# A change to a kernel

A Trainium2 kernel in raw Bass. Each change is traced through the code before it is run; then its result is given, and at the end why.

## The inputs

The reference program's inputs, by name, type and shape:

~~~text
L0_attn_x: float32 [4, 1024, 256]
L0_attn_Wq_down: float32 [256, 1024]
L0_attn_Wk_down: float32 [256, 1024]
L0_attn_Wv_down: float32 [256, 1024]
L0_attn_Wq_up_c: float32 [64, 8]
L0_attn_Wq_up_e: float32 [64, 8]
L0_attn_Wk_up_c: float32 [64, 8]
L0_attn_Wk_up_e: float32 [64, 8]
L0_attn_Wv_up: float32 [64, 16]
L0_attn_Wc: float32 [256, 256]
L0_ffn_gate_weight: float32 [8, 256]
L0_ffn_gate_up_proj: float32 [8, 512, 256]
L0_ffn_down_proj: float32 [8, 256, 256]
L0_ffn_similarity_matrix: float32 [8, 8]
~~~

## The kernel

This version passes the check below. Parts that the changes do not touch are left out, as marked.

~~~python
from contextlib import ExitStack
import numpy as np
import concourse.bass as bass
import concourse.mybir as mybir
F32 = mybir.dt.float32
F32R = mybir.dt.float32r
BF16 = mybir.dt.bfloat16
I32 = mybir.dt.int32
U32 = mybir.dt.uint32
ALU = mybir.AluOpType
ACT = mybir.ActivationFunctionType
AX = mybir.AxisListType
P = 128
# ... lines 14 to 16 left out
class Shapes:
    def __init__(self, x, gate_up, H=16):
        self.B, self.T, self.C = x.shape
        self.N = self.B * self.T
        self.NT = self.N // P
        self.E, f2, _ = gate_up.shape
        self.F = f2 // 2
        self.K = 2
        self.NB = -(-(self.K * self.N // P + self.E - 1) // 4) * 4
        self.CC = self.C // P
        self.Y0 = -(-self.NB * P // self.N) * self.N
        self.H = H
        self.DH = self.C // H
        assert self.C == 256 and self.F == 256 and self.NT % 8 == 0 and self.NB <= P
class Seq:
    def __init__(self, engine, sem):
        self.engine, self.sem, self.n = engine, sem, 0
    def then(self, instruction):
# ... lines 35 to 41 stand in the diff
    ng, nd = CC * 2 * F, CC * C
# ... lines 43 to 52 stand in the diff
        std, rstd, shift = (sb(n, [P, NT]) for n in ("std", "rstd", "shift"))
        middle = sb("middle", [P, CC, E])
        oh = sb("oh", [P, NT, 2, E], BF16)
# ... lines 56 to 62 left out
        lo, hi = sb("lo", [P, NT, 2]), sb("hi", [P, NT, 2])
        begin, begun = xT[0][:, 0, :].rearrange("p (t k e) -> p t k e", k=2, e=E), sb("begun", [P, NT, 2])
# ... lines 65 to 81 left out
        gate_in, sim_in = sem("gate_in"), sem("sim_in")
        x_in = [sem(f"x_in{j}") for j in range(5)] if x_d is not None else None
        xn_out = [sem(f"xn_out{j}") for j in range(RX)]
        w_in = [sem(f"w_in{j}") for j in range(2)]
        whi_done, wlo_done = sem("whi_done"), sem("wlo_done")
        stat_done, var_done, std_done, rs_done, xn_done = (
            sem(n) for n in ("stat_done", "var_done", "std_done", "rs_done", "xn_done"))
        turned, xt_done, scored, lgt_done, lg_done, lg_read = (
            sem(n) for n in ("turned", "xt_done", "scored", "lgt_done", "lg_done", "lg_read"))
        counted, ranked, placed, gap_done, odds_done, summed, centred = (
            sem(n) for n in ("counted", "ranked", "placed", "gap_done", "odds_done", "summed", "centred"))
        lo_made, hi_made, p_made, used, dvs = (sem(n) for n in ("lo_made", "hi_made", "p_made", "used", "dvs"))
# ... lines 94 to 100 left out
        def parts(e):
# ... lines 102 to 106 left out
        def piece(h):
            return h if h < 2 else h // 2 + 1
        with nc.Block(f"{name}_gate") as block:
            @block.sync
            def _(sp):
                def weights(e):
                    if e >= 2:
                        sp.wait_ge(wlo_done, 3 * (e - 1))
                    for part, src in ((slice(0, ng), gu_d), (slice(ng, None), dn_d)):
                        sp.dma_start(stage[e % 2][:, part].rearrange("p (c f) -> p c f", c=CC),
                                     src[e, :, :].rearrange("(c p) f -> p c f", p=P)).then_inc(w_in[e % 2], 16)
                def load(j):
                    at = slice(W * j, W * j + W) if j < 2 else slice(G * (j - 1), G * j)
                    sp.dma_start(X[:, at, :], x_t[:, at, :]).then_inc(x_in[j], 16)
                def store(h):
                    sp.wait_ge(xn_done, W * (h + 1))
                    sp.dma_start(xn_t[:, W * h:W * h + W, :], XN[h % RX][:, :, :]).then_inc(xn_out[h % RX], 16)
                sp.dma_start(gate_w[:, :, :], gate_d.rearrange("(c p) e -> p c e", p=P)).then_inc(gate_in, 16)
# ... lines 125 to 137 left out
            def _(pe):
# ... lines 139 to 205 left out
            def _(act):
# ... lines 207 to 249 left out
            def _(pool):
                for e in range(E):
                    for n, (src, (h, l)) in enumerate(parts(e)):
                        pool.wait_ge(whi_done, 3 * e + n + 1)
                        pool.tensor_tensor(l, src, h.bitcast(F32), ALU.subtract).then_inc(wlo_done, 1)
            @block.vector
            def _(dve):
# ... lines 257 to 398 left out
                T(dve.tensor_reduce(be_f[:, :], started[:, :, :], AX.X, ALU.add))
                T(dve.tensor_copy(block_expert[:, :], be_f[:, :]))
                dve.wait_ge(odds_done, 1)
                T(dve.tensor_scalar(weigh[:, :], odds[:, :], 1.0, None, ALU.add))
# ... lines 403 to 409 stand in the diff
        sb = lambda n, s, d=F32: ctx.enter_context(nc.sbuf_tensor(f"{name}_{n}", s, d))
        held = []
        def sem(n):
            held.append(nc.alloc_semaphore(f"{name}_{n}"))
            return held[-1]
        slot_u = sb("slot_u", [P, NB, 2], U32)
        block_expert = sb("block_expert", [P, NB], I32)
        R = 4
        x_turned, xhi_done, xlo_done, gu_done, silu_done, h_done, h_turned, hhi_done, hlo_done, y_done, y_copied = (
# ... lines 419 to 425 stand in the diff
            sem1 = lambda n: c1.enter_context(nc.semaphore(f"{name}_{n}"))
            xg = [sb1(f"xg{j}", [P, C]) for j in range(R)]
            y = [sb1(f"y{j}", [P, C]) for j in range(R)]
            x_hi, x_lo, h_hi, h_lo = ([sb1(f"{n}{j}", [P, CC, P], F32R) for j in range(2)]
                                      for n in ("x_hi", "x_lo", "h_hi", "h_lo"))
            act_g, h = ([sb1(f"{n}{j}", [P, F]) for j in range(2)] for n in ("act_g", "h"))
            psX, psH = ([ps1(f"{n}{j}", [P, 4, P])[:, 0:CC, :] for j in range(2)] for n in ("psX", "psH"))
            psG, psY = ([ps1(f"{n}{j}", [P, 512]) for j in range(2)] for n in ("psG", "psY"))
# ... lines 434 to 439 stand in the diff
                        if b >= R:
                            pool.wait_ge(x_turned, b - R + 1)
                        pool.indirect_dma_start(xg[b % R][:, :], None, xn_d[:, :],
                                                bass.IndirectOffsetOnAxis(ap=slot_u[:, b, 0:1], axis=0)
                                                ).then_inc(gathered[b % R], 16)
                    def scatter(b):
                        pool.wait_ge(y_copied, b + 1)
                        pool.indirect_dma_start(ys_d[:, :], bass.IndirectOffsetOnAxis(ap=slot_u[:, b, 1:2], axis=0),
                                                y[b % R][:, :], None).then_inc(stored[b % R], 16)
                    for b in range(R):
                        gather(b)
                    for b in range(NB + 2):
                        if b + R < NB:
                            gather(b + R)
                        if b >= 2:
                            scatter(b - 2)
                    for j in range(R):
                        pool.wait_ge(stored[j], 16 * (NB // R))
                @block.tensor
                def _(pe):
# ... lines 460 to 506 left out
                def _(act):
# ... lines 508 to 512 left out
                    for b in range(NB + 2):
# ... lines 514 to 518 left out
                        if b >= 2:
# ... lines 520 to 522 left out
                            act.activation(y[(b - 2) % R][:, :], psY[b % 2][:, 0:C], ACT.Copy).then_inc(y_copied, 1)
# ... lines 524 to 526 left out
                @block.vector
                def _(dve):
                    def low_x(b):
# ... lines 530 to 535 stand in the diff
                        if b < NB:
                            dve.wait_ge(silu_done, b + 1)
                            dve.tensor_tensor(h[b % 2][:, :], act_g[b % 2][:, :], psG[b % 2][:, F:2 * F], ALU.mult
                                              ).then_inc(h_done, 1)
                        if b + 2 < NB:
                            low_x(b + 2)
                        if 1 <= b <= NB:
                            dve.wait_ge(hhi_done, b)
                            dve.tensor_tensor(flat(h_lo[(b - 1) % 2]), flat(psH[(b - 1) % 2]),
                                              flat(h_hi[(b - 1) % 2]).bitcast(F32), ALU.subtract).then_inc(hlo_done, 1)
        if out_d is None:
            return held
        with ExitStack() as c1:
            sb1 = lambda n, s, d=F32: c1.enter_context(nc.sbuf_tensor(f"{name}_{n}", s, d))
            sem1 = lambda n: c1.enter_context(nc.semaphore(f"{name}_{n}"))
            R, W = 3, 4
# ... lines 552 to 558 left out
            block = c1.enter_context(nc.Block(f"{name}_combine"))
            @block.vector
            def _(dve):
                for t in range(NT):
                    g, j, a = t // W, t // W % R, t % W
                    row = X[:, t, :]
                    if a == 0:
                        dve.wait_ge(got[j], 32 * (g // R + 1))
                    dve.scalar_tensor_tensor(half[t % 2][:, :], yg[0][j][:, a, :], weight[:, 0, t:t + 1], row,
                                             ALU.mult, ALU.add).then_inc(half_done, 1)
                    dve.wait_ge(half_done, t + 1)
                    dve.scalar_tensor_tensor(row, yg[1][j][:, a, :], weight[:, 1, t:t + 1], half[t % 2][:, :],
                                             ALU.mult, ALU.add).then_inc(o_done, 1)
            @block.sync
            def _(sp):
                def fetch(g):
                    if g >= R:
                        sp.wait_ge(o_done, W * (g - R + 1))
                    for k in range(2):
                        sp.dma_start(yg[k][g % R][:, :, :], y_t[k, :, W * g:W * g + W, :]).then_inc(got[g % R], 16)
                for g in range(R):
                    fetch(g)
                for g in range(NG):
                    sp.wait_ge(o_done, W * g + W)
                    sp.dma_start(out_t[:, W * g:W * g + W, :], X[:, W * g:W * g + W, :]).then_inc(out_done, 16)
                    if g + R < NG:
# ... lines 585 to 596 stand in the diff
        self.low = sb("mask_low", [P, 2, P], BF16)
        self.high = sb("mask_high", [P, 2, P // 2], BF16)
def three(e, out, hi, lo, wts):
    k = 0
    n = 3 * len(hi)
    for a, b in ((hi, wts[0]), (lo, wts[0]), (hi, wts[1])):
        for c in range(len(hi)):
# ... lines 604 to 622 stand in the diff
    assert PER == 4 and CC == 2
    with ExitStack() as ctx:
        sb = lambda n, s, d=F32: ctx.enter_context(nc.sbuf_tensor(f"p_{n}", s, d))
# ... lines 626 to 652 stand in the diff
                             "turned", "xhi_done", "xlo_done"))
        packed, p_read, chi_done, summed, ehi_done, elo_done, v_made, v_out = (
            sem(n) for n in ("packed", "p_read", "chi_done", "summed", "ehi_done", "elo_done", "v_made", "v_out"))
        stored = {k: [sem(f"stored_{k}{j}") for j in range(2)] for k in ALL}
        y_t = ys_d[sh.Y0:sh.Y0 + 2 * sh.N, :].rearrange("(k t p) c -> k p t c", k=2, p=P)
        FOLDS = [(w, c) for w in (1, 0, 2) for c in range(CC)]
        def fold(n):
            w, c = FOLDS[n]
            src = fold_ps[w][c][:, 0:C]
            if w == 2:
                return src, 1.0, [k[:, c, 2 * C:3 * C] for k in w_eff]
            base = BASE[("qc", "kc")[w]] * P
            return (src.rearrange("p (g k d) -> p k g d", g=H, k=2), made.scale if w == 0 else 1.0,
                    [k[:, c, base:base + 2 * P].rearrange("p (k g d) -> p k g d", k=2, g=H) for k in w_eff])
        nc.clear_and_free_semaphores(held)
        with nc.Block("project") as block:
            @block.sync
            def _(sp):
# ... lines 671 to 675 left out
                def store(k, g):
                    j, b, at = g % 2, g // 2, (g % 2) * HALF
                    D = KD if k[0] == "k" else QD
                    for part, tile in enumerate((hi, lo)):
                        row = part * DH + (DH // 2 if k[1] == "e" else 0)
# ... lines 681 to 698 stand in the diff
                for g in range(NG):
                    sp.wait_ge(p_read, NP * g + 3)
                    store("kc", g)
                    sp.wait_ge(elo_done, 2 * g + 1)
                    store("ke", g)
                    sp.wait_ge(p_read, NP * g + 6)
# ... lines 705 to 709 left out
                for k in ALL:
# ... lines 711 to 713 left out
            def _(pe):
# ... lines 715 to 739 left out
                pe.wait_ge(up_in, 16 * 2 * 5)
                for w, c in FOLDS:
                    if c == 0:
                        pe.wait_ge(down_in[w], 16)
# ... lines 744 to 761 left out
            def _(act):
# ... lines 763 to 842 left out
            def _(dve):
# ... lines 844 to 880 left out
                def low_c(k, g):
# ... lines 882 to 884 left out
                    dve.tensor_tensor(lo[k][g % 2], psP[(NP * g + PACKS.index(k)) % 4][:, :],
                                      hi[k][g % 2].bitcast(F32), ALU.subtract).then_inc(p_read, 1)
# ... lines 887 to 904 left out
                dve.wait_ge(rope_in, 16)
# ... lines 906 to 917 left out
            def _(pool):
                def add(g):
                    pool.wait_ge(part_done, PER * (g + 1))
                    rows = X[:, PER * g:PER * g + PER, :]
                    pool.tensor_tensor(rows, rows, part0[g % 2][:, :, :], ALU.add).then_inc(xs_done, 1)
                def rotate(k, g):
                    n = ("ke", "qe").index(k)
                    pool.wait_ge(p_read, NP * g + PACKS.index(k) + 2)
# ... lines 926 to 928 left out
                    pool.wait_ge(summed, 2 * g + n + 1)
                    pool.wait_ge(ehi_done, 2 * g + n + 1)
                    if g >= 2:
# ... lines 932 to 938 stand in the diff
                pool.wait_ge(mask_made, 2)
                pool.wait_ge(ones, 1)
                Q = P // 2
                for g in range(2):
                    rows = slice(Q * g, Q * g + Q)
                    low, high = (lambda s, m=m: m[rows, s, :] for m in (made.low, made.high))
                    pool.affine_select(low(0), low(0), [[-1, P]], ALU.not_equal, 1.0, 0, 1).then_inc(mask_made, 1)
                    pool.affine_select(high(0), high(0), [[-1, Q]], ALU.is_ge, -BIG, 0, 1).then_inc(mask_made, 1)
                    pool.affine_select(low(1), low(1), [[-1, P]], ALU.not_equal, 1.0, Q - 1, 1).then_inc(mask_made, 1)
                    pool.affine_select(high(1), high(1), [[-1, Q]], ALU.is_gt, -BIG, 0, 1).then_inc(mask_made, 1)
                pool.wait_ge(mask_made, 10)
                for g in range(2):
                    rows = slice(Q * g, Q * g + Q)
                    top = made.low[rows, 1, 0:Q]
                    pool.affine_select(top, top, [[0, Q]], ALU.not_equal, 1.0, 0, 1).then_inc(mask_made, 1)
                pool.wait_ge(mask_made, 12)
# ... lines 955 to 957 left out
                for k, s in (("ke", "ks"), ("qe", "qs")):
                    for w in w_eff:
                        for c in range(CC):
                            src, out = (w[:, c, BASE[n] * P:(BASE[n] + 1) * P].rearrange("p (g two) -> p g two", two=2)
                                        for n in (k, s))
                            for way in range(2):
                                pool.tensor_copy(out[:, :, way], src[:, :, 1 - way]).then_inc(w_ready, 1)
# ... lines 965 to 971 left out
class Order:
# ... lines 973 to 981 left out
    def __init__(self, sh):
        self.G = sh.B * sh.H // 2
        self.n = self.PER * self.G
        assert sh.T == 2 * HALF and HALF == 4 * P
        assert sum(n for f in self.FILLS for _, _, n in f) == self.PER * HALF
        assert sum(self.span(*q)[1] for s in self.STEPS for q in s) == self.PER * HALF
        self.at_s, self.at_row, n = [], {}, 0
        for k in range(self.n):
            self.at_s.append(n)
            n += 2
            if k % self.PER == self.ACROSS and k // self.PER + 1 < self.G:
                self.at_row[k // self.PER + 1] = n
                n += 1
    def span(self, qh, kt):
        first = max(kt * P - qh * HALF, 0)
        return first, HALF - first
    def place(self, i, part):
# ... lines 999 to 1005 stand in the diff
    G, L, PER, at_s, at_row = order.G, order.LEAD, order.PER, order.at_s, order.at_row
    Q, K3, NM, NS, NP, NK, LAG = P // 2, 3 * DH, 2, 3, 5, 4, 3
    ident, mask_low, mask_high = consts["ident"], made.low, made.high
    with ExitStack() as ctx:
        sb = lambda n, s, d=F32: ctx.enter_context(nc.sbuf_tensor(f"h_{n}", s, d))
# ... lines 1011 to 1030 stand in the diff
        y_in = [sem(f"y_in{c}") for c in range(CC)]
        def masks(k):
            per = sum(1 for i in range(PER) if order.diagonal(i))
            return per * (k // PER) + sum(1 for i in range(k % PER + 1) if order.diagonal(i))
        with nc.Block("heads") as block:
            @block.sync
            def _(sp):
                def load(p):
                    r = p % NK
                    if p >= NK:
                        sp.wait_ge(s_filled, at_s[PER * (p - NK) + PER - 1] + 2)
                    for h in range(2):
                        k, q = (tile[r][64 * h:64 * h + K3, :].bitcast(F32) for tile in (KT, QT))
                        sp.dma_start(k[0:DH, :], KD[2 * p + h, 0:DH, :]).then_inc(loaded[r], 16)
                        sp.dma_start(k[DH:K3, :], KD[2 * p + h, :, :]).then_inc(loaded[r], 16)
                        sp.dma_start(q[0:2 * DH, :], QD[2 * p + h, :, :]).then_inc(loaded[r], 16)
                        sp.dma_start(q[2 * DH:K3, :], QD[2 * p + h, 0:DH, :]).then_inc(loaded[r], 16)
                def move(p):
                    if p == 0:
                        sp.wait_ge(row_done, 1)
                    else:
                        sp.wait_ge(s_read, at_row[p] + 1)
# ... lines 1053 to 1055 left out
                def store(p):
                    sp.wait_ge(o_read, p + 1)
# ... lines 1058 to 1062 left out
                def denominators(b):
                    for r in range(2):
                        sp.wait_ge(o_out[r], 64 * (PR // 2) * (b + 1))
                    sp.dma_start(den[:, :], OD[b * H:(b + 1) * H, DH, :].rearrange("h (s t) -> h s t", t=P)).then_inc(den_in, 16)
                def results(b, c):
                    if b >= 1:
                        sp.wait_ge(y_done, 8 * (b - 1) + 4 * (c + 1))
                    sp.dma_start(raw[:, c, :], OD[b * H + PR * c:b * H + PR * (c + 1), 0:DH, :]).then_inc(y_in[c], 16)
                def keep(b):
                    sp.wait_ge(rec_done, b + 1)
                    sp.dma_start(RD[b * H:(b + 1) * H, :].rearrange("h (s t) -> h s t", t=P), rec[:, :]).then_inc(rec_out, 16)
                def spread(b, c):
# ... lines 1075 to 1086 stand in the diff
                        store(p - 1)
                    if p + 1 < G:
                        move(p + 1)
# ... lines 1090 to 1107 left out
            def _(pe):
# ... lines 1109 to 1114 left out
                def most(k):
                    p, i = k // PER, k % PER
                    r, out = p % NK, psM[k % NM]
                    if i == 0:
                        pe.wait_ge(loaded[r], 128 * (p // NK + 1))
                    if k >= NM:
                        pe.wait_ge(m_read, k - NM + 1)
# ... lines 1122 to 1132 left out
                    m.then_inc(m_filled, 1)
                def score(k):
# ... lines 1135 to 1138 left out
                    for n, (qh, kt) in enumerate(order.STEPS[i]):
                        first, width = order.span(qh, kt)
                        at = order.place(i, n)
                        for h in range(2):
                            x = at_s[k] + h
                            if n == 0 and x >= NS:
                                pe.wait_ge(s_read, x - NS + 1)
# ... lines 1146 to 1148 left out
                            if n == len(order.STEPS[i]) - 1:
                                m.then_inc(s_filled, 1)
                def across(p, out):
                    pe.wait_ge(least_done, p + 1)
                    return pe.matmul(out[0:16, 0:P], least[p % 2][:, :, :].rearrange("p h t -> p (h t)"), ident[:, :],
                                     start=True, stop=True)
                def values(k):
                    p, i = k // PER, k % PER
                    if i == 0 and p >= 1:
                        pe.wait_ge(o_read, p)
                    if order.diagonal(i):
                        pe.wait_ge(masked, masks(k))
                    else:
                        pe.wait_ge(s_read, at_s[k] + 2)
                    for step, n in order.VALUES[i]:
                        qh, kt = order.STEPS[step][n]
                        first, width = order.span(qh, kt)
                        at = order.place(step, n)
                        for h in range(2):
                            for z in range(2):
                                j = 2 * h + z
                                src = prob[(k - i + step) % NP][:, h, at:at + width]
# ... lines 1171 to 1174 left out
                    if i == PER - 1:
                        m.then_inc(pv_done, 1)
                pe.wait_ge(cleared, 1)
                for k in range(PER + NM):
                    most(k)
                across(0, psS[NS - 1]).then_inc(row_turned, 1)
                for k in range(PER + NM, L):
                    most(k)
                pe.wait_ge(row_done, 1)
                for k in range(order.n):
# ... lines 1185 to 1187 left out
                    if k % PER == order.ACROSS and k // PER + 1 < G:
                        x = at_row[k // PER + 1]
                        pe.wait_ge(s_read, x - NS + 1)
                        across(k // PER + 1, psS[x % NS]).then_inc(s_filled, 1)
# ... lines 1192 to 1196 left out
            def _(act):
# ... lines 1198 to 1201 left out
                def out(p):
                    act.wait_ge(pv_done, p + 1)
                    if p >= 2:
                        act.wait_ge(o_out[p % 2], 64 * (p // 2))
                    act.activation(OT[p % 2][:, :, :], psO[:, :, :], ACT.Copy).then_inc(o_read, 1)
                act.wait_ge(row_turned, 1)
                row_of(psS[NS - 1], 0).then_inc(row_done, 1)
                for k in range(order.n):
                    p, i = k // PER, k % PER
                    for h in range(2):
                        x = at_s[k] + h
                        act.wait_ge(s_filled, x + 1)
                        act.activation(prob[k % NP][:, h, :], psS[x % NS][:, :], ACT.Exp).then_inc(s_read, 1)
                    if i == order.ACROSS and p + 1 < G:
                        x = at_row[p + 1]
                        act.wait_ge(s_filled, x + 1)
                        row_of(psS[x % NS], p + 1).then_inc(s_read, 1)
# ... lines 1219 to 1221 left out
            def inverse(dve, b):
                dve.wait_ge(den_in, 16 * (b + 1))
                if b >= 1:
                    dve.wait_ge(rec_out, 16 * b)
# ... lines 1226 to 1231 stand in the diff
                    r = p % 2
                    dve.wait_ge(m_filled, k + 1)
                    at = 0
                    for qt, first, n in order.FILLS[i]:
                        out = least[r][:, :, qt] if qt < 4 else part[r][:, first // HALF, :, qt - 4]
                        m = dve.tensor_reduce(out, psM[k % NM][:, :, at:at + n], AX.X, ALU.max, negate=True)
                        at += n
                    m.then_inc(m_read, 1)
                    if i == PER - 1:
                        dve.wait_ge(m_read, k + 1)
                        dve.tensor_tensor(least[r][:, :, 4:8], part[r][:, 0, :, :], part[r][:, 1, :, :], ALU.min
                                          ).then_inc(least_done, 1)
                    if k % (PER * PR) == 3 * PER and p >= PR:
                        inverse(dve, p // PR - 1)
# ... lines 1246 to 1254 stand in the diff
                    at = slice(q * HALF + z * HALF // 2, q * HALF + (z + 1) * HALF // 2)
                    y = Y[:, b, c, q * HALF:(q + 1) * HALF].rearrange("p (t z c) -> p t z c", z=2, c=Q)[:, :, z, :]
                    split = lambda a: a[:, c, at].rearrange("p (t c) -> p t c", c=Q)
                    pool.tensor_tensor(y, split(raw), split(wide), ALU.mult).then_inc(y_done, 1)
                for k in range(order.n):
                    p, i = k // PER, k % PER
                    if p >= PR and p % PR in (5, 6) and 3 <= i < 7:
                        pool.wait_ge(s_read, at_s[k])
# ... lines 1263 to 1265 left out
                    pool.wait_ge(s_read, at_s[k] + 2)
                    for at in order.diagonal(i):
                        block = prob[k % NP][:, :, at:at + P]
                        m = pool.affine_select(block, block, [[0, 2], [1, P]], ALU.is_ge, 0.0, 0, -1)
                    m.then_inc(masked, 1)
# ... lines 1271 to 1274 left out
def output(nc, sh, X, Y, made):
    B, C, CC, T = sh.B, sh.C, sh.CC, sh.T
    NG = sh.N // HALF
    w_c = made.w_c
    with ExitStack() as ctx:
        sb = lambda n, s, d=F32: ctx.enter_context(nc.sbuf_tensor(f"o_{n}", s, d))
        sem = lambda n: ctx.enter_context(nc.semaphore(f"o_{n}"))
        y_hi, y_lo = ([sb(f"{n}{j}", [P, CC, HALF], F32R) for j in range(2)] for n in ("y_hi", "y_lo"))
        psW = [ctx.enter_context(nc.psum_tensor(f"o_psW{j}", [P, 2, C], F32)) for j in range(4)]
        yhi_done, ylo_done, summed, x_done = (sem(n) for n in ("yhi_done", "ylo_done", "summed", "x_done"))
        cols = lambda g: slice((g % 2) * HALF, (g % 2 + 1) * HALF)
        with nc.Block("output") as block:
            @block.scalar
            def _(act):
                for g in range(NG):
                    if g >= 2:
                        act.wait_ge(summed, 2 * (g - 1))
                    act.activation(y_hi[g % 2][:, :, :], Y[:, g // 2, :, cols(g)], ACT.Copy).then_inc(yhi_done, 1)
            @block.vector
            def _(dve):
                def low(g):
                    dve.wait_ge(yhi_done, g + 1)
                    dve.tensor_tensor(y_lo[g % 2][:, :, :], Y[:, g // 2, :, cols(g)], y_hi[g % 2][:, :, :].bitcast(F32),
                                      ALU.subtract).then_inc(ylo_done, 1)
                low(0)
                for g in range(NG):
                    if g + 1 < NG:
                        low(g + 1)
                    for u in range(2):
                        n = 2 * g + u
                        rows = X[:, 2 * n:2 * n + 2, :]
                        dve.wait_ge(summed, n + 1)
                        dve.tensor_tensor(rows, psW[n % 4][:, :, :], rows, ALU.add).then_inc(x_done, 1)
            @block.tensor
            def _(pe):
                for g in range(NG):
                    pe.wait_ge(ylo_done, g + 1)
                    for u in range(2):
                        n = 2 * g + u
                        if n >= 4:
                            pe.wait_ge(x_done, n - 3)
                        for a in range(2):
                            t = 2 * u + a
                            y = [[s[g % 2][:, c, t * P:(t + 1) * P] for c in range(CC)] for s in (y_hi, y_lo)]
                            w = [[w_c[s][:, c, :] for c in range(CC)] for s in range(2)]
                            m = three(pe, psW[n % 4][:, a, :], y[0], y[1], w)
                        m.then_inc(summed, 1)
def make_constants(nc, sh, ctx):
    NT, E, NB = sh.NT, sh.E, sh.NB
    sb = lambda n, s, d=F32: ctx.enter_context(nc.sbuf_tensor(n, s, d))
# ... lines 1325 to 1331 left out
    with nc.semaphore("made") as made, nc.Block("constants") as block:
        @block.gpsimd
        def _(pool):
            pool.memset(c["ident"][:, :], 0.0).then_inc(made, 1)
            pool.memset(c["ones"][:, :], 1.0).then_inc(made, 1)
            pool.memset(c["eps"][:, :], EPS)
            small = dict(allow_small_or_imprecise_dtypes=True)
            pool.iota(c["iota_e"][:, :], [[1, E]], 0, 0, **small)
            pool.iota(c["iota_e8"][:, :], [[1, E]], E, 0, **small)
            pool.iota(c["iota_b"][:, :], [[1, NB]], 0, 0, **small)
            pool.iota(c["slot_id"][:, :], [[P, NB]], 0, 1, **small)
            pool.iota(c["p_idx"][:, :], [[0, 1]], 0, 1, **small)
            pool.wait_ge(made, 2)
            pool.affine_select(c["ident"][:, :], c["ident"][:, :], [[-1, P]], ALU.not_equal, 1.0, 0, 1)
            pool.memset(c["ones_b"][:, :], 1.0).then_inc(made, 1)
            pool.iota(c["iota_fb"][:, :], [[1, P]], 0, 0, **small)
            pool.wait_ge(made, 3)
            pool.affine_select(c["upper_b"][:, :], c["ones_b"][:, :], [[1, P]], ALU.is_gt, 0.0, 0, -1)
    return c
def program(nc, sh, x, wq_down, wk_down, wv_down, ups, wc, gate, gate_up, down, sim, rope, out):
    dram = lambda n, s: nc.dram_tensor(n, s, F32).ap()
    xn, ys = dram("xn", [sh.N, sh.C]), dram("ys", [sh.Y0 + 2 * sh.N, sh.C])
# ... lines 1354 to 1368 stand in the diff
    freqs = np.arange(T, dtype=np.float32)[:, None] * inv[None, :]
    emb = np.concatenate((freqs, freqs), axis=-1)
    sign = np.where(np.arange(D) % 2 == 0, np.float32(-1), np.float32(1))
    tables = np.stack((np.cos(emb), np.sin(emb) * sign)).astype(np.float32)
    return np.tile(tables.transpose(0, 2, 1), (1, H, 1))
def kernel(**inputs):
# ... lines 1375 to 1378 left out
    sh = Shapes(x, a["ffn_gate_up_proj"])
    given = {
        "x": x.reshape(sh.N, sh.C),
# ... lines 1382 to 1392 left out
    ups = ((d["wq_up_c"], d["wq_up_e"]), (d["wk_up_c"], d["wk_up_e"]), (d["wv_up"],))
# ... lines 1394 to 1397 left out
~~~

## The check

Each version is built for the chip and then run in the instruction-level simulator with its race detector on. The run must end, and the outputs must be finite and agree with the reference within bounds. A version can fail by a data race, a semaphore race, a deadlock, NaN or inf, wrong values, a read of memory that it has not written, or a refusal by the build. The simulator fills memory that was never written with NaN and refuses most reads of bytes that still belong to an earlier tile. The race detector takes semaphore waits and drains, with what follows from them, as order. Queue order serves between TensorE's matmuls and transposes, except in the row-tile case below; on another engine it does not order a compute instruction's write after an earlier compute instruction's read, whatever the distance. It also counts as data races, when nothing orders them, two engines on one PSUM bank and 32-partition quadrant, reads included; two matmuls from different row tiles of one tiling mode into one bank and quadrant; and two Pool instructions in which different Q7 cores both read or both write the same 16 partitions, the cores being counted from each operand's start partition. A wait on an engine's compute instruction covers its earlier compute instructions. Most reads of SBUF or PSUM bytes last written under another tensor's name are refused, padding included.

## Change 1, to the kernel above

~~~diff
--- before.py
+++ after.py
@@ -35,7 +35,7 @@
         self.n += 1
         instruction.then_inc(self.sem, 1)
         self.engine.wait_ge(self.sem, self.n)
-def gate(nc, sh, name, sem, X, weight, x_d, gate_d, sim_d, gu_d, dn_d, xn_d, wgu, wdn, slot_u, block_expert, consts):
+def gate(nc, sh, name, sem, X, weight, x_d, gate_d, sim_d, gu_d, dn_d, xn_d, wgu, wdn, slot_u, block_expert, spare, consts):
     NT, E, C, F, CC, NB = sh.NT, sh.E, sh.C, sh.F, sh.CC, sh.NB
     W, G, RX = 4, 8, 3
     NH, NQ, CH = NT // W, NT // G, 2 * NT // 8
@@ -43,10 +43,15 @@
     with ExitStack() as ctx:
         sb = lambda n, s, d=F32: ctx.enter_context(nc.sbuf_tensor(f"{name}_{n}", s, d))
         ps = lambda n, s: ctx.enter_context(nc.psum_tensor(f"{name}_{n}", s, F32))
-        XN = [sb(f"XN{j}", [P, W, C]) for j in range(RX)]
-        xT = [sb(f"xT{j}", [P, CC, W * P]) for j in range(2)]
-        lgT = [sb(f"lgT{j}", [E, W * P]) for j in range(2)]
-        stage = [sb(f"stage{j}", [P, ng + nd]) for j in range(2)]
+        room = [0]
+        def part(width):
+            room[0] += width
+            return spare[:, room[0] - width:room[0]]
+        XN = [part(W * C).rearrange("p (t c) -> p t c", c=C) for j in range(RX)]
+        xT = [part(CC * W * P).rearrange("p (c n) -> p c n", c=CC) for j in range(2)]
+        lgT = [part(W * P)[0:E, :] for j in range(2)]
+        stage = [part(ng + nd) for j in range(2)]
+        assert room[0] <= SPARE
         gate_w = sb("gate", [P, CC, E])
         sim = sb("sim", [P, E, E])
         stats, mv = sb("stats", [P, NT, 6]), sb("mv", [P, NT, 2])
@@ -403,7 +408,7 @@
                 T(dve.reciprocal(weigh[:, :], weigh[:, :]))
                 T(dve.tensor_scalar(weight[:, 0, :], weigh[:, :], 0.5, None, ALU.mult))
                 T(dve.tensor_tensor(weight[:, 1, :], weight[:, 0, :], odds[:, :], ALU.mult))
-def moe(nc, sh, name, X, weight, x_d, out_d, gate_d, sim_d, gu_d, dn_d, xn_d, ys_d, wgu, wdn, consts, out_done):
+def moe(nc, sh, name, X, weight, x_d, out_d, gate_d, sim_d, gu_d, dn_d, xn_d, ys_d, wgu, wdn, consts, out_done, spare, early):
     NT, E, C, F, CC, NB = sh.NT, sh.E, sh.C, sh.F, sh.CC, sh.NB
     ctx = ExitStack()
     with ctx:
@@ -419,7 +424,7 @@
             sem(n) for n in ("x_turned", "xhi_done", "xlo_done", "gu_done", "silu_done", "h_done", "h_turned",
                              "hhi_done", "hlo_done", "y_done", "y_copied"))
         gathered, stored = ([sem(f"{n}{j}") for j in range(R)] for n in ("gathered", "stored"))
-        gate(nc, sh, name, sem, X, weight, x_d, gate_d, sim_d, gu_d, dn_d, xn_d, wgu, wdn, slot_u, block_expert, consts)
+        gate(nc, sh, name, sem, X, weight, x_d, gate_d, sim_d, gu_d, dn_d, xn_d, wgu, wdn, slot_u, block_expert, spare, consts)
         with ExitStack() as c1:
             sb1 = lambda n, s, d=F32: c1.enter_context(nc.sbuf_tensor(f"{name}_{n}", s, d))
             ps1 = lambda n, s, d=F32: c1.enter_context(nc.psum_tensor(f"{name}_{n}", s, d))
@@ -434,6 +439,10 @@
             flat = lambda t: t[:, :, :].rearrange("p c n -> p (c n)")
             assert NB % R == 0
             with nc.Block(f"{name}_experts") as block:
+                if early is not None:
+                    @block.sync
+                    def _(sp):
+                        early.load(sp)
                 @block.gpsimd
                 def _(pool):
                     def gather(b):
@@ -530,6 +539,8 @@
                         dve.wait_ge(xhi_done, b + 1)
                         dve.tensor_tensor(flat(x_lo[b % 2]), flat(psX[b % 2]), flat(x_hi[b % 2]).bitcast(F32), ALU.subtract
                                           ).then_inc(xlo_done, 1)
+                    if early is not None:
+                        early.clear(dve)
                     low_x(0)
                     low_x(1)
                     for b in range(NB + 2):
@@ -585,12 +596,12 @@
                         fetch(g + R)
                 sp.wait_ge(out_done, 16 * NG)
 HALF = 512
+SPARE = 9 * 1024
 PACKS = ("ke", "ks", "kc", "qe", "qs", "qc")
 BASE = {"kc": 0, "ke": 1, "qc": 2, "qe": 3, "ks": 6, "qs": 7}
 class AttentionWeights:
-    def __init__(self, nc, sh, ctx, w_d, up_d, wc_d, rope_d):
+    def __init__(self, nc, sh, ctx):
         sb = lambda n, s, d=F32: ctx.enter_context(nc.sbuf_tensor(f"a_{n}", s, d))
-        self.w_d, self.up_d, self.wc_d, self.rope_d = w_d, up_d, wc_d, rope_d
         self.scale = float(sh.DH) ** -0.5
         self.w_eff = [sb(f"w_eff{k}", [P, sh.CC, 4 * sh.C], F32R) for k in range(2)]
         self.w_c = [sb(f"w_c{k}", [P, sh.CC, sh.C], F32R) for k in range(2)]
@@ -604,19 +615,49 @@
             m = e.matmul(out, a[c], b[c], start=(k == 0), stop=(k == n - 1))
             k += 1
     return m
-def attention(nc, sh, X, weight, ys_d, w_d, up_d, wc_d, rope_d, consts, held):
+class Early:
+    def __init__(self, nc, sh, ctx, spare, w_d, up_d, wc_d, rope_d):
+        self.sh, self.w_d, self.up_d, self.wc_d, self.rope_d = sh, w_d, up_d, wc_d, rope_d
+        size = sh.H // 2 * sh.C
+        self.down = [spare[:, w * size:(w + 1) * size].rearrange("p (r c) -> p r c", c=sh.C) for w in range(3)]
+        at = 3 * size
+        self.up = spare[:, at:at + 6 * sh.DH].rearrange("p (w d) -> p w d", w=3)
+        at += 6 * sh.DH
+        self.wc = spare[:, at:at + sh.CC * sh.C].rearrange("p (c n) -> p c n", c=sh.CC)
+        at += sh.CC * sh.C
+        self.rope = spare[:, at:at + 2 * sh.T].rearrange("p (a t) -> p a t", a=2)
+        sem = lambda n: ctx.enter_context(nc.semaphore(f"early_{n}"))
+        self.up_clear, self.up_in, self.wc_in, self.rope_in = (sem(n) for n in ("up_clear", "up_in", "wc_in", "rope_in"))
+        self.down_in = [sem(f"down_in{w}") for w in range(3)]
+    def clear(self, dve):
+        dve.memset(self.up[:, :, :], 0.0).then_inc(self.up_clear, 1)
+    def load(self, sp):
+        DH = self.sh.DH
+        for w in (1, 0, 2):
+            sp.dma_start(self.down[w][:, :, :], self.w_d[w].rearrange("(r p) c -> p r c", p=P)).then_inc(self.down_in[w], 16)
+        sp.dma_start(self.rope[:, :, :], self.rope_d.rearrange("a p t -> p a t")).then_inc(self.rope_in, 16)
+        sp.dma_start(self.wc[:, :, :], self.wc_d.rearrange("(c p) n -> p c n", p=P)).then_inc(self.wc_in, 16)
+        sp.wait_ge(self.up_clear, 1)
+        for w in (1, 0, 2):
+            for h in range(2):
+                at = h * DH
+                for piece in self.up_d[w]:
+                    width = piece.shape[1]
+                    sp.dma_start(self.up[64 * h:64 * h + 64, w, at:at + width], piece).then_inc(self.up_in, 16)
+                    at += width
+def attention(nc, sh, X, weight, ys_d, early, spare, consts, held):
     with ExitStack() as ctx:
-        made = AttentionWeights(nc, sh, ctx, w_d, up_d, wc_d, rope_d)
+        made = AttentionWeights(nc, sh, ctx)
         VP = ctx.enter_context(nc.sbuf_tensor("a_VP", [P, sh.B, sh.T // P, sh.H, sh.DH + 1], F32))
         dram = lambda n, s: nc.dram_tensor(n, s, F32).ap()
         QD, KD = (dram(f"a_{n}", [sh.B * sh.H, 2 * sh.DH, sh.T]) for n in ("QD", "KD"))
         OD = dram("a_OD", [sh.B * sh.H, 32, sh.T])
         RD = dram("a_RD", [sh.B * sh.H, sh.T])
-        project(nc, sh, X, weight, ys_d, VP, QD, KD, made, consts, held)
+        project(nc, sh, X, weight, ys_d, VP, QD, KD, made, early, spare, consts, held)
         Y = ctx.enter_context(nc.sbuf_tensor("a_Y", [P, sh.B, sh.CC, sh.T], F32))
-        heads(nc, sh, VP, QD, KD, OD, RD, Y, made, consts)
+        heads(nc, sh, VP, QD, KD, OD, RD, Y, made, spare, consts)
         output(nc, sh, X, Y, made)
-def project(nc, sh, X, weight, ys_d, VP, QD, KD, made, consts, held):
+def project(nc, sh, X, weight, ys_d, VP, QD, KD, made, early, spare, consts, held):
     C, CC, H, DH, T, PR = sh.C, sh.CC, sh.H, sh.DH, sh.T, sh.H // 2
     NG, PER, NP, NF = sh.N // HALF, HALF // P, len(PACKS), 3
     ident, w_eff, w_c = consts["ident"], made.w_eff, made.w_c
@@ -626,27 +667,24 @@
         sem = lambda n: ctx.enter_context(nc.semaphore(f"p_{n}"))
         two = lambda n, s, d=F32: [sb(f"{n}{j}", s, d) for j in range(2)]
         ALL = ("ke", "qe", "kc", "qc")
-        rope = sb("rope", [P, 2, T])
+        rope, wc, up, down = early.rope, early.wc, early.up, early.down
         stats, mv = two("stats", [P, PER, 6]), two("mv", [P, PER, 2])
         std, rstd, shift = two("std", [P, PER]), two("rstd", [P, PER]), two("shift", [P, PER])
         x_hi, x_lo = two("x_hi", [P, CC, HALF], F32R), two("x_lo", [P, CC, HALF], F32R)
-        parts = sb("parts", [P, 4 * len(ALL), HALF], F32R)
-        hi, lo = ({k: [parts[:, 4 * i + 2 * s + j, :] for j in range(2)] for i, k in enumerate(ALL)} for s in range(2))
+        last = sb("last", [P, 4, HALF], F32R)
+        area = [spare[:, i * HALF:(i + 1) * HALF].bitcast(F32R) for i in range(12)] + [last[:, i, :] for i in range(4)]
+        hi, lo = ({k: [area[4 * i + 2 * s + j] for j in range(2)] for i, k in enumerate(ALL)} for s in range(2))
         es, t1, t2 = ({k: sb(f"{n}_{k}", [P, HALF]) for k in ("ke", "qe")} for n in ("es", "t1", "t2"))
         XN = two("XN", [P, PER, C])
         part0 = two("part0", [P, PER, C])
         yg = [[sb(f"yg{k}{j}", [P, PER, C]) for j in range(NF)] for k in range(2)]
-        down = [parts[:, 4 * w:4 * w + 4, :].bitcast(F32).rearrange("p a (b c) -> p (a b) c", c=C) for w in range(3)]
-        up = sb("up", [P, 3, 2 * DH])
-        wc = sb("wc", [P, CC, C])
         psT = [ctx.enter_context(nc.psum_tensor(f"p_psT{c}", [P, HALF], F32)) for c in range(CC)]
         psP = [ctx.enter_context(nc.psum_tensor(f"p_psP{j}", [P, HALF], F32)) for j in range(4)]
         psV = [ctx.enter_context(nc.psum_tensor(f"p_psV{u}", [P, 2, C], F32)) for u in range(2)]
         fold_ps = [[psP[0], psP[1]], [psP[2], psP[3]], [psV[0].rearrange("p a c -> p (a c)"), psV[1].rearrange("p a c -> p (a c)")]]
-        up_clear, up_in, wc_in, rope_in, ones, mask_made = (
-            sem(n) for n in ("up_clear", "up_in", "wc_in", "rope_in", "ones", "mask_made"))
+        up_in, wc_in, rope_in, down_in = early.up_in, early.wc_in, early.rope_in, early.down_in
+        ones, mask_made = sem("ones"), sem("mask_made")
         folded, fhi_done, flo_done, w_ready = (sem(n) for n in ("folded", "fhi_done", "flo_done", "w_ready"))
-        down_in = [sem(f"down_in{w}") for w in range(3)]
         y_in = [sem(f"y_in{j}") for j in range(NF)]
         part_done, xs_done, x_done, counted, var_done, std_done, rs_done, xn_done, turned, xhi_done, xlo_done = (
             sem(n) for n in ("part_done", "xs_done", "x_done", "counted", "var_done", "std_done", "rs_done", "xn_done",
@@ -681,18 +719,7 @@
                         sp.dma_start(D[b * H:(b + 1) * H, row:row + DH // 2, at:at + HALF],
                                      tile[k][j].bitcast(F32)).then_inc(stored[k][j], 16)
                 fetch(0)
-                sp.wait_ge(up_clear, 1)
-                for w in (1, 0, 2):
-                    sp.dma_start(down[w][:, :, :], made.w_d[w].rearrange("(r p) c -> p r c", p=P)).then_inc(down_in[w], 16)
-                    for h in range(2):
-                        at = h * DH
-                        for piece in made.up_d[w]:
-                            width = piece.shape[1]
-                            sp.dma_start(up[64 * h:64 * h + 64, w, at:at + width], piece).then_inc(up_in, 16)
-                            at += width
                 fetch(1)
-                sp.dma_start(rope[:, :, :], made.rope_d.rearrange("a p t -> p a t")).then_inc(rope_in, 16)
-                sp.dma_start(wc[:, :, :], made.wc_d.rearrange("(c p) n -> p c n", p=P)).then_inc(wc_in, 16)
                 fetch(2)
                 fetch(3)
                 fetch(4)
@@ -932,7 +959,6 @@
                         pool.wait_ge(stored[k][g % 2], 32 * (g // 2))
                     pool.tensor_tensor(lo[k][g % 2], es[k][:, :], hi[k][g % 2].bitcast(F32), ALU.subtract
                                        ).then_inc(elo_done, 1)
-                pool.memset(up[:, :, :], 0.0).then_inc(up_clear, 1)
                 pool.memset(made.low[:, :, :], 0.0).then_inc(mask_made, 1)
                 pool.memset(made.high[:, :, :], 0.0).then_inc(mask_made, 1)
                 pool.memset(VP[:, :, :, :, DH:DH + 1].rearrange("p b t h o -> p (b t) (h o)"), 1.0).then_inc(ones, 1)
@@ -999,7 +1025,7 @@
         return sum(self.span(*q)[1] for q in self.STEPS[i][:part])
     def diagonal(self, i):
         return [self.place(i, n) for n, (qh, kt) in enumerate(self.STEPS[i]) if kt * P >= qh * HALF]
-def heads(nc, sh, VP, QD, KD, OD, RD, Y, made, consts):
+def heads(nc, sh, VP, QD, KD, OD, RD, Y, made, spare, consts):
     B, T, CC, H, DH = sh.B, sh.T, sh.CC, sh.H, sh.DH
     PR = H // 2
     order = Order(sh)
@@ -1011,20 +1037,21 @@
         sem = lambda n: ctx.enter_context(nc.semaphore(f"h_{n}"))
         QT = [sb(f"QT{r}", [P, T], F32R) for r in range(NK)]
         KT = [sb(f"KT{r}", [P, T], F32R) for r in range(NK)]
-        prob = [sb(f"prob{r}", [P, 2, HALF]) for r in range(NP)]
+        prob = [spare[:, r * 2 * HALF:(r + 1) * 2 * HALF].rearrange("p (h n) -> p h n", h=2) for r in range(NP)]
         part = [sb(f"part{r}", [P, 2, 2, 4]) for r in range(2)]
         least = [sb(f"least{r}", [P, 2, 8]) for r in range(2)]
         row = [sb(f"row{r}", [16, P], F32R) for r in range(2)]
         OT = [sb(f"OT{r}", [P, 2, HALF // 2]) for r in range(2)]
         den, rec = sb("den", [P, P]), sb("rec", [P, P])
-        raw, wide = (sb(n, [P, CC, T]) for n in ("raw", "wide"))
+        raw, wide = (spare[:, at:at + CC * T].rearrange("p (c t) -> p c t", c=CC)
+                     for at in (NP * 2 * HALF, NP * 2 * HALF + CC * T))
         psM = [ctx.enter_context(nc.psum_tensor(f"h_psM{j}", [P, 2, HALF], F32)) for j in range(NM)]
         psS = [ctx.enter_context(nc.psum_tensor(f"h_psS{j}", [P, HALF], F32)) for j in range(NS)]
         psO = ctx.enter_context(nc.psum_tensor("h_psO", [P, 2, HALF // 2], F32))
-        cleared, ones, m_filled, m_read, least_done, s_filled, s_read, masked, pv_done, o_read, row_done, row_turned = (
-            sem(n) for n in ("cleared", "ones", "m_filled", "m_read", "least_done", "s_filled", "s_read", "masked",
+        cleared, m_filled, m_read, least_done, s_filled, s_read, masked, pv_done, o_read, row_done, row_turned = (
+            sem(n) for n in ("cleared", "m_filled", "m_read", "least_done", "s_filled", "s_read", "masked",
                              "pv_done", "o_read", "row_done", "row_turned"))
-        loaded = [sem(f"loaded{r}") for r in range(NK)]
+        loaded, ones = ([sem(f"{n}{r}") for r in range(NK)] for n in ("loaded", "ones"))
         moved = [sem(f"moved{r}") for r in range(2)]
         o_out = [sem(f"o_out{r}") for r in range(2)]
         den_in, rec_done, rec_out, y_done = (sem(n) for n in ("den_in", "rec_done", "rec_out", "y_done"))
@@ -1075,12 +1102,14 @@
                     sp.wait_ge(rec_out, 16 * (b + 1))
                     sp.dma_start(wide[:, c, :], RD[b * H + PR * c:b * H + PR * (c + 1), :].unsqueeze(1).to_broadcast([PR, DH, T])
                                  ).then_inc(y_in[c], 16)
-                sp.wait_ge(ones, 2 * NK)
                 for p in range(NK - 1):
+                    sp.wait_ge(ones[p], 2)
                     load(p)
                 move(0)
                 for p in range(G):
                     b, m = p // PR - 1, p % PR
+                    if p == 0:
+                        sp.wait_ge(ones[NK - 1], 2)
                     if p + NK - 1 < G:
                         load(p + NK - 1)
                     if p >= 1:
@@ -1226,6 +1255,9 @@
                 dve.reciprocal(rec[:, :], den[:, :]).then_inc(rec_done, 1)
             @block.vector
             def _(dve):
+                for r in (0, 1):
+                    for h in range(2):
+                        dve.memset(KT[r][64 * h + 32:64 * h + 64, :].bitcast(F32), 1.0).then_inc(ones[r], 1)
                 dve.memset(psO[:, :, :], 0.0).then_inc(cleared, 1)
                 for k in range(order.n):
                     p, i = k // PER, k % PER
@@ -1246,9 +1278,10 @@
                 inverse(dve, B - 1)
             @block.gpsimd
             def _(pool):
-                for r in range(NK):
+                for r in (2, 3):
                     for h in range(2):
-                        pool.memset(KT[r][64 * h + 32:64 * h + 64, :].bitcast(F32), 1.0).then_inc(ones, 1)
+                        pool.memset(KT[r][64 * h + 32:64 * h + 64, :].bitcast(F32), 1.0).then_inc(ones[r], 1)
+                    pool.wait_ge(ones[r], 2)
                 def scaled(b, c, q, z):
                     if q == 0 and z == 0:
                         pool.wait_ge(y_in[c], 32 * (b + 1))
@@ -1354,15 +1387,18 @@
     with ExitStack() as ctx:
         consts = make_constants(nc, sh, ctx)
         out_done = ctx.enter_context(nc.semaphore("out_done"))
+        spare = ctx.enter_context(nc.sbuf_tensor("spare", [P, SPARE], F32))
+        early = Early(nc, sh, ctx, spare, (wq_down, wk_down, wv_down), ups, wc, rope)
         X = ctx.enter_context(nc.sbuf_tensor("X", [P, sh.NT, sh.C], F32))
         weight = ctx.enter_context(nc.sbuf_tensor("weight", [P, 2, sh.NT], F32))
         def ffn(name, src, dst):
             with ExitStack() as c:
                 wgu = [c.enter_context(nc.sbuf_tensor(f"{name}_wgu{k}", [P, sh.E * sh.CC * 2 * sh.F], F32R)) for k in range(2)]
                 wdn = [c.enter_context(nc.sbuf_tensor(f"{name}_wdn{k}", [P, sh.E * sh.CC * sh.C], F32R)) for k in range(2)]
-                return moe(nc, sh, name, X, weight, src, dst, gate, sim, gate_up, down, xn, ys, wgu, wdn, consts, out_done)
+                return moe(nc, sh, name, X, weight, src, dst, gate, sim, gate_up, down, xn, ys, wgu, wdn, consts, out_done, spare,
+                           early if dst is None else None)
         held = ffn("m1", x, None)
-        attention(nc, sh, X, weight, ys, (wq_down, wk_down, wv_down), ups, wc, rope, consts, held)
+        attention(nc, sh, X, weight, ys, early, spare, consts, held)
         ffn("m2", None, out)
 def rope_tables(T, D, H):
     inv = np.float32(1.0) / np.float32(10000.0) ** (np.arange(0, D, 2, dtype=np.float32) / np.float32(D))
~~~

### Trace

1. Hunks in order.
 - `gate` takes `spare`. `XN`, `xT`, `lgT` and `stage` become column ranges of it, with an assert against `SPARE`.
 - `moe` takes `spare` and `early`, and passes `spare` to `gate`.
 - The experts block gains a sync program `early.load(sp)`, and the vector program gains `early.clear(dve)`.
 - `SPARE = 9 * 1024`. `AttentionWeights` loses its DRAM handles.
 - The new class `Early` has views `down`, `up`, `wc`, `rope` and seven semaphores.
 - In `project`, the first 12 `hi`/`lo` pieces move into `spare` and the last 4 go to `last`. The weight loads and the Pool memset of `up` go away.
 - In `heads`, `prob`, `raw` and `wide` move into `spare`. `ones` becomes four semaphores. The memsets of `KT[0]` and `KT[1]` go to Vector, and Pool keeps 2 and 3.
 - `program` allocates `spare` and `early` before `X`.

2. Shapes. `x_in` has 5 members and `load(4)` covers tiles 24 to 32, so NT=32. T is 2*HALF=1024, so B=4. `begin` splits 512 columns as t*k*e = 32*2*E, so E=8. DH=16, CC=2, C=256.

3. Does gate fit in 9216 columns? `XN` takes 3*1024=3072. `xT` takes 2*1024, ending at 5120. `lgT` takes 2*512, ending at 6144. `stage` takes 2*(1024+512)=3072, ending at 9216. The assert `room[0] <= SPARE` holds with equality. The ranges are disjoint, and the shapes equal the old ones: `part(W * P)[0:E, :]` gives [8,512].

4. Early layout. `size` = 8*256=2048, so `down` fills 0 to 6144, `up` 6144 to 6240, `wc` to 6752 and `rope` to 8800. All of it is inside 9216, with no overlap.

5. Do the early writes meet live gate bytes? `down` lands on `XN`, `xT` and `lgT`; `up`, `wc` and `rope` land on `stage`. Gate's engines work in their own Block, which ends before `{name}_experts` begins. The store of `XN` by DMA is the asynchronous reader. Its final wait is in left-out lines, yet the gather in the experts block reads `xn_d` rows, which already needs those stores landed. The DMAs into `stage` are counted on `w_in`. Apart from `early.load` and `early.clear`, the experts block works on `xg`, `y`, `x_hi`, `act_g` and similar tensors, plus the weight tensors, and nothing else there touches `spare`.

6. `up` within the experts block. Vector issues `dve.memset(self.up[:, :, :], 0.0).then_inc(self.up_clear, 1)`, with no wait before it. SP queues three `down` loads, rope and wc, which are disjoint from `up`, then `sp.wait_ge(self.up_clear, 1)`, then the pieces. Pieces per w are 2, 2 and 1, times two halves: 10 DMAs, 160 increments. The reader has `pe.wait_ge(up_in, 16 * 2 * 5)` = 160. The partial values are never waited for, which respects the rule in the Trainium skill's DMA page that only the full count means landed data.

7. Loads still in flight when the experts block ends: are they covered? PE waits `down_in[w]` for 16, and Vector waits `rope_in` for 16. The wait for `wc_in` is in left-out lines; it existed already, and the semaphore is still counted to 16 by one DMA. `nc.clear_and_free_semaphores(held)` clears what `held` lists, made by `nc.alloc_semaphore` in `moe`. The early semaphores come from `nc.semaphore` in program's own context and are not in it. `load` runs only for m1, since `early if dst is None else None` gives None for m2, so no count doubles.

8. Aliasing in project. Old `down[w]` covered parts 4w to 4w+3, which is columns 2048w to 2048w+2047. New `down[w]` covers the same columns, and `area[i]` is at 512*i for i below 12. For ke (i=0) the pieces 0 to 3 lie on `down[0]`, as before; qe lies on `down[1]`, kc on `down[2]`, and qc is in `last`. The byte relations between fold reads and `hi`/`lo` writes are therefore identical, so the waits that ordered them keep their pairs. `area` stops at 6144, so `up`, `wc` and `rope` stay whole. Bitcasts are between 4-byte dtypes.

9. Removed waits. `sp.wait_ge(up_clear, 1)` in project went with the Pool memset, which was Pool's first instruction there. That edge ordered only the memset. Printed uses of `up_clear` are all gone.

10. heads layout. NP is 5 there: `prob` takes 5*1024=5120, `raw` 5120 to 7168, `wide` 7168 to 9216. It fits exactly. Project's stores read `area` by DMA; the loop `for k in ALL:` at the end of its SP program is partly left out, but the same stores read memory that was freed before. `prob` is written by ScalarE before PE or Pool reads it, through `s_read` and `masked`. `raw` and `wide` are DMA-written and read after `y_in[c]` reaches 32 per batch.

11. `ones`. Vector makes two increments on each of `ones[0]` and `ones[1]`; Pool makes two on each of `ones[2]` and `ones[3]`. SP: p=0,1,2 each wait 2 and then load. `move(0)` waits for `row_done`, and then at p=0 `ones[NK - 1]` precedes `load(3)`. Could this deadlock? `row_done` needs PE's `most` for k below PER+NM, pairs 0 and 1, both loaded earlier. Pool's `pool.wait_ge(ones[r], 2)` waits on its own two memsets. No cycle appears. For p of 4 or more the slot was already ordered by its first use. The memset rows 32 to 63 and 96 to 127 overlap the loaded rows 32 to 47 and 96 to 111, and every load follows its wait. Vector start partitions 32 and 96 with 32 rows are plain quadrants. The two Pool memsets of one tile touch different partitions.

12. SBUF. Combine of m2: X 32 KiB, spare 36, weights 96, `yg` 24, `half` 2, small ones about 4, giving near 194 KiB. The tightest is project, in bytes: X 32768, weight 256, spare 36864, `w_eff` 16384, `w_c` 4096, masks 768, VP 34816, small statistics 352, `x_hi`/`x_lo` 16384, `last` 8192, `es`/`t1`/`t2` 12288, `XN` 8192, `part0` 8192, `yg` 24576. The sum is 204128. Constants of roughly 2.5 KB bring it to about 206700, against about 208 KiB in the Trainium skill's SBUF page. Heads: 36+32+34+32+21+32 plus about 9 is near 196 KiB. All fit.

13. m2's gate rewrites `spare`. The last heads accesses, Pool reads of `raw` and `wide`, precede the output block, and their DMAs were all waited for. The bytes carry one tensor name throughout, so the name rule is not touched. Semaphore count: seven moved ones plus three more `ones`, while project's total stays equal.

14. Weighing. No fault was found. The riskiest new access is SP's early load of `down` over `XN`, `xT` and `lgT`, closed by the gate Block's end and by the xn stores having to land before the gather. Behind it is the piece load into `up`, closed by `sp.wait_ge(self.up_clear, 1)`. Residual risk sits in left-out lines that might use a removed name. The forecast is a pass.

Verdict before the run: it passes the check (chance of passing: 89 in 100).

### Result

The version passed the check. It also gave the right result on a Trainium2 chip.

## Why change 1 passed

A near version failed with a data race:

~~~text
RaceCondition: Serialization hazard (Pool instruction with Q7 core 0 writing SBUF partitions 32-47 then Pool instruction with Q7 core 2 writing SBUF partitions 32-47): the earlier instruction is Pool instruction #257 and engine Pool is only synchronized with Pool instructions through #256 when the current instruction issues; two Q7 cores both reading, or both writing, the same 16 SBUF partitions at the same time can corrupt data and hang the Pool engine (seen on trn2 hardware). Make the Pool engine wait for the earlier instruction's completion before it issues the current one.
Earlier instruction:
[cut]
~~~

From that version to this one:

~~~diff
--- before.py
+++ after.py
@@ -1282,4 +1282,5 @@
                     for h in range(2):
                         pool.memset(KT[r][64 * h + 32:64 * h + 64, :].bitcast(F32), 1.0).then_inc(ones[r], 1)
+                    pool.wait_ge(ones[r], 2)
                 def scaled(b, c, q, z):
                     if q == 0 and z == 0:
~~~

The easiest place to break is Pool's start in `heads`. `KT[r][64 * h + 32:64 * h + 64, :]` with h=0 starts at partition 32, so Q7 core 0 writes 32-47. `affine_select` on `prob[k % NP][:, :, at:at + P]` starts at 0, so core 2 writes 32-47. The tiles differ, but the rule, from the message, concerns cores and partitions, not bytes.

The near version lacks only `pool.wait_ge(ones[r], 2)`. Its message names core 0, then core 2, on 32-47, with Pool synchronized only through #256. Likely #257 is the h=0 memset of `KT[3]`, and the later instruction is the first `affine_select`; the message prints neither name.

The old kernel had `sp.wait_ge(ones, 2 * NK)` before any load, so Pool's wait on `s_read` likely implied all the memsets. The change loads slots 0 to 2 and calls `move(0)` before `sp.wait_ge(ones[NK - 1], 2)`, so `s_read` no longer implies that `KT[3]` is filled. The added wait makes Pool itself observe both memsets of each slot. The PE and SP lines that carry the order for slot 2 are partly left out.

The trace in hindsight. The forecast was right, but the trace missed the nearest danger. Step 11 quotes `pool.wait_ge(ones[r], 2)` and tests it for deadlock only; it compares the two memsets of one tile and never compares them with the later Pool work starting at partition 0. Step 14 therefore ranks other accesses as riskiest. The byte sum recounts to 204128, and the column layouts of gate and heads both end at 9216. Steps 5, 7, 10 and 13 rest partly on left-out lines: the end of the gate's stores, the `wc_in` wait, project's closing waits and the last waits in heads. Step 12 estimates the constants. The pass settles those doubts for this version, and the removed names of step 14.

To carry over. When Pool memsets starting at a nonzero partition lose the common wait that held back later work, count the Q7 cores from each operand's start. Check that Pool waits for those memsets before an instruction with another start touches the same partitions, even in another tile.
